# A change to a kernel

A Trainium2 kernel in raw Bass. Each change is traced through the code before it is run; then its result is given, and at the end why.

## The inputs

From the reference program:

~~~python
kernel_name = 'mk_dlrm_tower_d1_rec_r8_0f9653'
~~~

The reference program's inputs, by name, type and shape:

~~~text
dense_ctx: float32 [2048, 16]
ids: int32 [2048, 39]
tbl_0: float32 [125000, 16]
tbl_1: float32 [12500, 16]
tbl_2: float32 [1000, 16]
tbl_3: float32 [12500, 16]
tbl_4: float32 [12500, 16]
tbl_5: float32 [125000, 16]
tbl_6: float32 [125000, 16]
tbl_7: float32 [1250, 16]
tbl_8: float32 [1000, 16]
tbl_9: float32 [125000, 16]
tbl_10: float32 [1250, 16]
tbl_11: float32 [12500, 16]
tbl_12: float32 [12500, 16]
tbl_13: float32 [125000, 16]
tbl_14: float32 [1000, 16]
tbl_15: float32 [12500, 16]
tbl_16: float32 [1000, 16]
tbl_17: float32 [125000, 16]
tbl_18: float32 [1250, 16]
tbl_19: float32 [12500, 16]
tbl_20: float32 [1250, 16]
tbl_21: float32 [12500, 16]
tbl_22: float32 [1000, 16]
tbl_23: float32 [1250, 16]
tbl_24: float32 [1000, 16]
tbl_25: float32 [12500, 16]
tbl_26: float32 [125000, 16]
tbl_27: float32 [1250, 16]
tbl_28: float32 [1000, 16]
tbl_29: float32 [12500, 16]
tbl_30: float32 [125000, 16]
tbl_31: float32 [125000, 16]
tbl_32: float32 [1000, 16]
tbl_33: float32 [1250, 16]
tbl_34: float32 [1250, 16]
tbl_35: float32 [12500, 16]
tbl_36: float32 [1000, 16]
tbl_37: float32 [12500, 16]
tbl_38: float32 [125000, 16]
W_top1: float32 [272, 512]
b_top1: float32 [512]
W_top2: float32 [512, 256]
b_top2: float32 [256]
W_top3: float32 [256, 1]
L0_rec_W1: float32 [128, 39, 39]
L0_rec_b1: float32 [128]
L0_rec_W2: float32 [128, 128, 39]
L0_rec_b2: float32 [128]
~~~

## The kernel

This version passes the check below. Lines that stand in the diff are not repeated here, as marked.

~~~python
from contextlib import ExitStack
import concourse.bass as bass
from concourse import mybir
F32 = mybir.dt.float32
F32R = mybir.dt.float32r
I32 = mybir.dt.int32
ALU = mybir.AluOpType
ACT = mybir.ActivationFunctionType
AX = mybir.AxisListType
P = 128
M = 39
D = 16
S = 128
SHIFTS = (M + 1) // 2
PER = P // M
# ... lines 16 to 22 stand in the diff
RING = 5
SLOTS = QUAD * NB
ACT_BANKS = (0, 3, 5, 7)
BLOCKS = [min(BANK, M - BANK * n) for n in range(NB)]
ACT_BLOCKS = [BLOCKS[n] if n in ACT_BANKS else 0 for n in range(NB)]
DVE_BLOCKS = [0 if n in ACT_BANKS else BLOCKS[n] for n in range(NB)]
NA = sum(ACT_BLOCKS)
NF = sum(DVE_BLOCKS)
ACT_UPTO = [sum(ACT_BLOCKS[:n + 1]) for n in range(NB)]
DVE_UPTO = [sum(DVE_BLOCKS[:n + 1]) for n in range(NB)]
LEAVES = NA + 1
ADDS = 5
SETS = 4
LAG = 2
PAIR = 2 * D
QUADS = PAIR // QUAD
# ... lines 39 to 53 stand in the diff
        def sem(name):
            return ctx.enter_context(nc.semaphore(name))
        w2h = sb("w2h", [P, M * S], F32R)
        w2l = sb("w2l", [P, M * S], F32R)
        leaves = sb("leaves", [P, SETS, LEAVES, S])
        leaves_flat = leaves[:].rearrange("p a b c -> p (a b c)")
        w2f = leaves_flat[:, 0:M * S]
        w1c = sb("w1c", [P, KT, S])
        w1t = sb("w1t", [P, KT, S])
        ident = sb("ident", [P, P])
        b1c = sb("b1c", [P, 1])
        b2r = sb("b2r", [P, S])
# ... lines 66 to 72 stand in the diff
        x1h = sb("x1h", [P, 2, QUAD * P], F32R)
# ... lines 74 to 91 stand in the diff
        b_in = sem("b_in")
        mlp_in = sem("mlp_in")
# ... lines 94 to 106 stand in the diff
        x1_sum = sem("x1_sum")
        x1_set = sem("x1_set")
        high_set = sem("high_set")
        low_set = sem("low_set")
        z1q_set = sem("z1q_set")
        z1_set = sem("z1_set")
        bank_full = sem("bank_full")
        fma = sem("fma")
# ... lines 115 to 122 stand in the diff
        m_r1 = sem("m_r1")
        m_h2 = sem("m_h2")
# ... lines 125 to 133 stand in the diff
            if isinstance(v, int) and v <= 0:
                return
            eng.wait_ge(s, v)
        def iterations(eng, body):
            body(0, True, False)
# ... lines 139 to 148 stand in the diff
            sp.dma_start(w1t[0:KR, 1:KT, :], w1b[:, 1:KT, :]).then_inc(w1_in, 16)
            sp.dma_start(b1c[:, :], b1.rearrange("(p a) -> p a", a=1)).then_inc(b_in, 16)
            sp.dma_start(w2f, w2).then_inc(w2_in, 16)
            sp.dma_start(b2r[:, :], b2.rearrange("(a s) -> a s", a=1).broadcast_to([P, S])).then_inc(b_in, 16)
            sp.dma_start(wt1s[:, 0:2, :], wt1[0:2 * P, :].rearrange("(k p) n -> p k n", p=P)).then_inc(mlp_in, 16)
            sp.dma_start(wt1s[0:DN, 2, :], wt1[2 * P:2 * P + DN, :]).then_inc(mlp_in, 16)
            sp.dma_start(wt2s[:, :, :], wt2.rearrange("(k p) n -> p k n", p=P)).then_inc(mlp_in, 16)
# ... lines 156 to 171 stand in the diff
            pool.wait_ge(set_up, 1)
            pool.affine_select(out=ident[:, :], in_=ident[:, :], compare_op=ALU.not_equal, fill=1.0, base=0,
                               pattern=[[-1, P]], channel_multiplier=1).then_inc(set_up, 1)
            def gather(u, f0, f1):
                for f in range(f0, f1):
                    pool.indirect_dma_start(
                        out=emb[:, u, f * D:(f + 1) * D], out_offset=None, in_=tables[f],
                        in_offset=bass.IndirectOffsetOnAxis(ap=idx[:, u, f:f + 1], axis=0)).then_inc(gathered[u], 16)
            def body(it, first, last):
                for t in range(PAIR):
                    u, d = divmod(t, D)
                    ahead = 1 if d < EARLY else 2
                    blk = u + ahead
                    v = blk % 2
                    if not (last and blk > 1):
                        if d == EARLY:
                            wait(pool, idx_in[v], it, 16, 16 * (blk // 2 + 1))
                            wait(pool, x0_set, it, 2, blk - 1)
                    if d == D - 2:
                        wait(pool, z1q_set, it, QUADS, (u + 1) * 4)
                        wait(pool, z1_set, it, 2, u)
                        pool.tensor_tensor(z1q[:, u, 0:2, :], z1q[:, u, 0:2, :], z1q[:, u, 2:4, :], ALU.add).then_inc(z1h, 1)
                        wait(pool, z1h, it, 2, u + 1)
                        pool.tensor_tensor(z1q[:, u, 0, :], z1q[:, u, 0, :], z1q[:, u, 1, :], ALU.add).then_inc(z1_set, 1)
                    r = t % SETS
                    wait(pool, scaled, it, PAIR * NA, (t + 1) * NA)
                    wait(pool, fma, it, PAIR * NF, (t + 1) * NF)
                    steps = [(leaves[:, r, 0:8, :], leaves[:, r, 8:16, :]),
                             (leaves[:, r, 0:4, :], leaves[:, r, 4:8, :]),
                             (leaves[:, r, 0:2, :], leaves[:, r, 2:4, :]),
                             (leaves[:, r, 0, :], leaves[:, r, 1, :]),
                             (leaves[:, r, 0, :], leaves[:, r, 16, :])]
                    for k, (a, b) in enumerate(steps):
                        if k:
                            wait(pool, tree, it, PAIR * ADDS, t * ADDS + k)
                        pool.tensor_tensor(a, a, b, ALU.add).then_inc(tree, 1)
                    if not (last and blk > 1):
                        done = M - 15 if ahead == 2 else -15
                        gather(v, GATHERS[d] - done, GATHERS[d + 1] - done)
            pool.wait_ge(idx_in[0], 16)
            gather(0, 0, M)
            pool.wait_ge(idx_in[1], 16)
            gather(1, 0, 15)
            iterations(pool, body)
        @block.scalar
        def _(act):
            def arrange(it, u, blk):
                wait(act, gathered[u], it, 16 * M, 16 * M * (blk // 2 + 1))
                wait(act, fma, it, PAIR * NF, (blk - 1) * D * NF)
# ... lines 221 to 241 stand in the diff
                act.activation(x1f[:, q % 2, :], ps[:, X1, :], ACT.Relu, bias=b1c[:, :]).then_inc(x1_set, 1)
# ... lines 243 to 260 stand in the diff
                            wait(act, bank_full, it, PAIRB, t * NB + n + 1)
                        for k in range(ACT_BLOCKS[n]):
                            a = (ACT_UPTO[n - 1] if n else 0) + k
                            m = n * BANK + k
                            slot = LEAVES - 1 if a == 0 else a - 1
                            act.activation(leaves[:, r, slot, :], ps[:, n % RING, k * S:(k + 1) * S], ACT.Copy,
                                           scale=x0[:, u, d, m:m + 1]).then_inc(scaled, 1)
                        s = (t % QUAD) * NB + n
# ... lines 269 to 320 stand in the diff
                wait(dve, bank_full, it, PAIRB, (q - 1) * SLOTS)
# ... lines 322 to 328 stand in the diff
                blk, d = divmod(t, D)
# ... lines 330 to 336 stand in the diff
                    dve.scalar_tensor_tensor(out=acc, in0=total, scalar=0.0, in1=acc, op0=ALU.max,
                                             op1=ALU.add).then_inc(x2_set, 1)
            def body(it, first, last):
                for t in range(PAIR):
                    u, d = divmod(t, D)
                    r = t % SETS
                    for n in range(NB):
                        if DVE_BLOCKS[n]:
                            wait(dve, bank_full, it, PAIRB, t * NB + n + 1)
                        for k in range(DVE_BLOCKS[n]):
                            f = (DVE_UPTO[n - 1] if n else 0) + k
                            m = n * BANK + k
                            own = leaves[:, r, LEAVES - 2 + f % 2, :]
                            start = own
                            if f == 0:
                                start = b2r[:, :]
                            elif f == 1:
                                wait(dve, scaled, it, PAIR * NA, t * NA + 1)
                            else:
                                wait(dve, fma, it, PAIR * NF, t * NF + f - 1)
                            dve.scalar_tensor_tensor(out=own, in0=ps[:, n % RING, k * S:(k + 1) * S],
                                                     scalar=x0[:, u, d, m:m + 1], in1=start,
                                                     op0=ALU.mult, op1=ALU.add).then_inc(fma, 1)
                        s = (t % QUAD) * NB + n
# ... lines 361 to 366 stand in the diff
                            multiply(it, q, (s - 5) // 3)
                        if s == 31:
                            split_x1(it, q)
# ... lines 370 to 431 stand in the diff
                            wait(pe, low_set, it, QUADS, q)
                            wait(pe, high_set, it, QUADS, q)
                        g = t * NB + n - RING
                        tt, nn = divmod(g, NB)
                        if nn in ACT_BANKS:
                            wait(pe, scaled, it, PAIR * NA, tt * NA + ACT_UPTO[nn])
                        else:
                            wait(pe, fma, it, PAIR * NF, tt * NF + DVE_UPTO[nn])
                        par, at = (t // QUAD) % 2, (t % QUAD) * P
                        hi, lo = x1h[:, par, at:at + P], x1l[:, par, at:at + P]
                        w = slice(n * BANK * S, (n * BANK + BLOCKS[n]) * S)
                        dst = ps[:, n % RING, 0:BLOCKS[n] * S]
                        pe.matmul(dst, hi, w2h[:, w], start=True, stop=False)
                        pe.matmul(dst, hi, w2l[:, w], start=False, stop=False)
# ... lines 446 to 496 stand in the diff
    from concourse.bass_utils import run_bass_kernel_spmd
    a = {k: np.asarray(v) for k, v in inputs.items()}
# ... lines 499 to 509 stand in the diff
    }
    arrays = {n: np.ascontiguousarray(x) for n, x in arrays.items()}
    nc = bacc.Bacc("TRN2", target_bir_lowering=False, num_devices=1)
# ... lines 513 to 519 stand in the diff
~~~

## The check

Each version is built for the chip and then run in the instruction-level simulator with its race detector on. The run must end, and the outputs must be finite and agree with the reference within bounds. A version can fail by a data race, a semaphore race, a deadlock, NaN or inf, wrong values, a read of memory that it has not written, or a refusal by the build. The simulator fills memory that was never written with NaN and refuses most reads of bytes that still belong to an earlier tile. The race detector takes semaphore waits and drains, with what follows from them, as order. Queue order serves between TensorE's matmuls and transposes, except in the row-tile case below; on another engine it does not order a compute instruction's write after an earlier compute instruction's read, whatever the distance. It also counts as data races, when nothing orders them, two engines on one PSUM bank and 32-partition quadrant, reads included; two matmuls from different row tiles of one tiling mode into one bank and quadrant; and two Pool instructions in which different Q7 cores both read or both write the same 16 partitions, the cores being counted from each operand's start partition. A wait on an engine's compute instruction covers its earlier compute instructions. Most reads of SBUF or PSUM bytes last written under another tensor's name are refused, padding included.

## Change 1, to the kernel above

~~~diff
--- before.py
+++ after.py
@@ -16,7 +16,9 @@
 KT = -(-SHIFTS // PER)
 KR = PER * M
 WIDE = M + SHIFTS - 1
-WINS = PER - 1 + SHIFTS
+LOW = 64
+XR = LOW + WIDE
+USES = KT + 2
 QUAD = 4
 BANK = 4
 NB = -(-M // BANK)
@@ -39,15 +41,13 @@
 PAIRB = PAIR * NB
 EARLY = 9
 GATHERS = [(M - 15) * d // EARLY for d in range(EARLY + 1)] + [M - 15 + 15 * (d - EARLY) // (D - EARLY) for d in range(EARLY + 1, D + 1)]
-def cin_kernel(nc, tables, ids, dense_t, w1a, w1b, b1, w2, b2, wt1, bt1, wt2, bt2, wt3, out):
+def cin_kernel(nc, tables, ids, dense_t, sel, w1a, w1b, b1, w2, b2, wt1, bt1, wt2, bt2, wt3, out):
     B = ids.shape[0]
     NBLK = B // P
     ITERS = NBLK // 2
     DN = dense_t.shape[0]
     N1 = wt1.shape[1] // P
     N2 = wt2.shape[1] // P
-    CH = 512
-    NCH = B // CH
     with ExitStack() as ctx:
         def sb(name, shape, dt=F32):
             return ctx.enter_context(nc.sbuf_tensor(name, shape, dt))
@@ -66,7 +66,9 @@
         idx = sb("idx", [P, 2, M], I32)
         emb = sb("emb", [P, 2, M * D])
         x0 = sb("x0", [P, 2, D, WIDE])
-        win = sb("win", [P, QUAD, WINS * M])
+        xs = sb("xs", [XR, QUAD * P], F32R)
+        sels = sb("sels", [XR, (KT + 1) * KR], F32R)
+        self_ = sb("self", [XR, (KT + 1) * KR])
         fac = sb("fac", [P, 2, QUAD * P])
         pair = sb("pair", [P, KT, QUAD * P])
         x1f = sb("x1f", [P, 2, QUAD * P])
@@ -74,18 +76,16 @@
         x1l = sb("x1l", [P, 2, QUAD * P], F32R)
         z1q = sb("z1q", [P, 2, QUAD, P])
         z2p = sb("z2p", [P, 2, S])
-        z1 = sb("z1", [P, NBLK, P])
-        z2 = sb("z2", [P, NBLK, S])
         wt1s = sb("wt1s", [P, 3, N1 * P])
         wt2s = sb("wt2s", [P, N1, N2 * P])
         wt3s = sb("wt3s", [P, N2])
         bt1s = sb("bt1s", [P, N1])
         bt2s = sb("bt2s", [P, N2])
-        dts = sb("dts", [DN, B])
-        yrow = pair[0:1, :, :].rearrange("p a b -> p (a b)")[:, 0:B]
-        z2t = leaves_flat[:, 0:2 * CH].rearrange("p (a c) -> p a c", a=2)
-        h1 = leaves_flat[:, 2 * CH:(2 + 2 * N1) * CH].rearrange("p (a m c) -> p a m c", a=2, m=N1)
-        h2 = leaves_flat[:, (2 + 2 * N1) * CH:(2 + 2 * N1 + 2 * N2) * CH].rearrange("p (a m c) -> p a m c", a=2, m=N2)
+        dts = sb("dts", [DN, 2, P])
+        z2t = sb("z2t", [S, P])
+        h1 = sb("h1", [P, N1, P])
+        h2 = sb("h2", [P, N2, P])
+        yrow = sb("yrow", [1, 2, P])
         ps = ctx.enter_context(nc.psum_tensor("ps", [P, 8, 512], F32))
         TR, X1 = RING, RING + 2
         w1_in = sem("w1_in")
@@ -94,13 +94,18 @@
         w2_in = sem("w2_in")
         set_up = sem("set_up")
         w1_zero = sem("w1_zero")
+        xs_zero = sem("xs_zero")
         w1_sum = sem("w1_sum")
         w2_high = sem("w2_high")
         w2_low = sem("w2_low")
         idx_in = [sem("idx_in0"), sem("idx_in1")]
         gathered = [sem("gathered0"), sem("gathered1")]
         x0_set = sem("x0_set")
-        win_set = sem("win_set")
+        sel_in = sem("sel_in")
+        sel_set = sem("sel_set")
+        dense_in = [sem("dense_in0"), sem("dense_in1")]
+        hi0_set = sem("hi0_set")
+        lo0_set = sem("lo0_set")
         turned = sem("turned")
         fac_set = sem("fac_set")
         pair_set = sem("pair_set")
@@ -115,8 +120,6 @@
         scaled = sem("scaled")
         tree = sem("tree")
         x2_set = sem("x2_set")
-        z1_out = [sem("z1_out0"), sem("z1_out1")]
-        z2_out = [sem("z2_out0"), sem("z2_out1")]
         m_turn = sem("m_turn")
         m_z2t = sem("m_z2t")
         m_h1 = sem("m_h1")
@@ -125,9 +128,9 @@
         m_r2 = sem("m_r2")
         m_y = sem("m_y")
         m_yc = sem("m_yc")
-        y_out = sem("y_out")
+        y_out = [sem("y_out0"), sem("y_out1")]
         z1h = sem("z1h")
-        MLP_LOADS = 7
+        MLP_LOADS = 6
         block = ctx.enter_context(nc.Block())
         def wait(eng, s, it, per, k):
             v = it * per + k
@@ -139,10 +142,14 @@
             with eng.Fori(1, ITERS - 1) as it:
                 body(it, False, False)
             body(ITERS - 1, False, True)
+        out_rows = out.rearrange("(k b) a -> k (b a)", b=P)
         @block.sync
         def _(sp):
             for u in range(2):
                 sp.dma_start(idx[:, u, :], ids[u * P:(u + 1) * P, :]).then_inc(idx_in[u], 16)
+            sp.dma_start(self_[:, :], sel).then_inc(sel_in, 16)
+            for u in range(2):
+                sp.dma_start(dts[:, u, :], dense_t[:, u * P:(u + 1) * P]).then_inc(dense_in[u], 16)
             sp.dma_start(w1c[0:KR, :, :], w1a).then_inc(w1_in, 16)
             sp.wait_ge(w1_zero, 1)
             sp.dma_start(w1t[M:KR, 0, :], w1b[M:KR, 0, :]).then_inc(w1_in, 16)
@@ -156,16 +163,23 @@
             sp.dma_start(wt3s[:, :], wt3).then_inc(mlp_in, 16)
             sp.dma_start(bt1s[:, :], bt1).then_inc(mlp_in, 16)
             sp.dma_start(bt2s[:, :], bt2).then_inc(mlp_in, 16)
-            sp.dma_start(dts[:, :], dense_t).then_inc(mlp_in, 16)
             def body(it, first, last):
                 for u in range(2):
+                    if not first or u == 1:
+                        blk = u - 1
+                        v = blk % 2
+                        wait(sp, m_yc, it, 2, blk + 1)
+                        sp.dma_start(out_rows[bass.ds(it * 2 + blk, 1), :], yrow[0:1, v, :]).then_inc(y_out[v], 16)
+                        if not (last and u == 1):
+                            sp.dma_start(dts[:, v, :], dense_t[:, bass.ds((it * 2 + blk + 2) * P, P)]).then_inc(dense_in[v], 16)
                     if not last:
                         wait(sp, gathered[u], it, 16 * M, 16 * M)
                         sp.dma_start(idx[:, u, :], ids[bass.ds((it * 2 + u + 2) * P, P), :]).then_inc(idx_in[u], 16)
             iterations(sp, body)
-            sp.wait_ge(m_yc, NCH)
-            sp.dma_start(out.rearrange("b a -> a b"), yrow[:, :]).then_inc(y_out, 16)
-            sp.wait_ge(y_out, 16)
+            sp.wait_ge(m_yc, NBLK)
+            sp.dma_start(out_rows[NBLK - 1:NBLK, :], yrow[0:1, 1, :]).then_inc(y_out[1], 16)
+            for u in range(2):
+                sp.wait_ge(y_out[u], 16 * ITERS)
         @block.gpsimd
         def _(pool):
             pool.memset(ident[:, :], 0.0).then_inc(set_up, 1)
@@ -221,21 +235,13 @@
                 src = emb[:, u, :].rearrange("p (f d) -> p d f", d=D)
                 act.copy(x0[:, u, :, 0:M], src)
                 act.copy(x0[:, u, :, M:WIDE], src[:, :, 0:WIDE - M]).then_inc(x0_set, 1)
-            def windows(it, q, i):
-                blk, quad = divmod(q, 4)
-                if i == 0:
-                    wait(act, x0_set, it, 2, blk + 1)
-                    wait(act, turned, it, QUADS * (KT + 1), q * (KT + 1))
-                x = x0[:, blk % 2, quad * QUAD + i, 0:1]
-                row = [list(e) for e in x.ap][0]
-                src = [bass.AP(tensor=x.tensor, offset=x.offset, ap=[row, [step, n], [1, M]])
-                       for step, n in ((0, PER - 1), (1, SHIFTS))]
-                act.copy(win[:, i, 0:(PER - 1) * M].rearrange("p (k i) -> p k i", i=M), src[0]).then_inc(win_set, 1)
-                act.copy(win[:, i, (PER - 1) * M:].rearrange("p (k i) -> p k i", i=M), src[1]).then_inc(win_set, 1)
+            def high_x0(it, q):
+                wait(act, turned, it, QUADS * USES, q * USES + 1)
+                act.copy(xs[0:WIDE, :], ps[0:WIDE, TR + q * USES % 2, :]).then_inc(hi0_set, 1)
             def factor(it, q):
-                wait(act, turned, it, QUADS * (KT + 1), q * (KT + 1) + 1)
+                wait(act, turned, it, QUADS * USES, q * USES + 2)
                 wait(act, pair_set, it, QUADS * KT, (q - 1) * KT)
-                act.copy(fac[0:KR, q % 2, :], ps[0:KR, TR, :]).then_inc(fac_set, 1)
+                act.copy(fac[0:KR, q % 2, :], ps[0:KR, TR + (q * USES + 1) % 2, :]).then_inc(fac_set, 1)
             def relu_x1(it, q):
                 wait(act, x1_sum, it, QUADS, q + 1)
                 wait(act, z1q_set, it, QUADS, q - 1)
@@ -243,18 +249,22 @@
                 wait(act, x1_set, it, QUADS, q + 1)
                 wait(act, bank_full, it, PAIRB, (q - 1) * SLOTS)
                 act.copy(x1h[:, q % 2, :], x1f[:, q % 2, :]).then_inc(high_set, 1)
-            def keep_sums(it, blk):
-                u = blk % 2
-                wait(act, z1_set, it, 2, blk + 1)
-                act.dma_start(z1[:, bass.ds(it * 2 + blk, 1), :], z1q[:, u, 0:1, :]).then_inc(z1_out[u], 16)
-                wait(act, x2_set, it, PAIR, (blk + 1) * D)
-                act.dma_start(z2[:, bass.ds(it * 2 + blk, 1), :], z2p[:, u:u + 1, :]).then_inc(z2_out[u], 16)
+            def relu_h1(it, blk):
+                wait(act, m_h1, it, 2, blk + 1)
+                for m in range(N1):
+                    act.activation(h1[:, m, :], ps[:, X1, m * P:(m + 1) * P], ACT.Relu, bias=bt1s[:, m:m + 1]).then_inc(m_r1, 1)
+            def relu_h2(it, blk):
+                wait(act, m_h2, it, 2, blk + 1)
+                for m in range(N2):
+                    act.activation(h2[:, m, :], ps[:, X1, m * P:(m + 1) * P], ACT.Relu, bias=bt2s[:, m:m + 1]).then_inc(m_r2, 1)
+            def copy_y(it, blk):
+                wait(act, m_y, it, 2, blk + 1)
+                wait(act, y_out[blk % 2], it, 16, 16 * (blk // 2))
+                act.copy(yrow[0:1, blk % 2, :], ps[0:1, X1, 0:P]).then_inc(m_yc, 1)
             def body(it, first, last):
                 for t in range(PAIR):
                     u, d = divmod(t, D)
                     r = t % SETS
-                    if d == 3 and not (first and u == 0):
-                        keep_sums(it, u - 1)
                     wait(act, x2_set, it, PAIR, t - SETS + 1)
                     for n in range(NB):
                         if ACT_BLOCKS[n]:
@@ -269,52 +279,52 @@
                         q = t // QUAD + 1
                         if d == EARLY and n == 5 and not (last and u == 1):
                             arrange(it, (u + 1) % 2, u + 1)
-                        if s in range(26, 38, 3) and not (last and q + 1 >= QUADS):
-                            windows(it, q + 1, (s - 26) // 3)
+                        if s == 34 and not (last and q + 1 >= QUADS):
+                            high_x0(it, q + 1)
+                        if not (first and u == 0):
+                            if (q % 4, s) == (2, 0):
+                                relu_h1(it, u - 1)
+                            if (q % 4, s) == (2, 4):
+                                relu_h2(it, u - 1)
+                            if (q % 4, s) == (2, 8):
+                                copy_y(it, u - 1)
                         if last and q == QUADS:
                             continue
                         if s == 2:
                             factor(it, q)
                         if s == 30:
                             relu_x1(it, q)
+            act.wait_ge(sel_in, 16)
+            act.copy(sels[:, :], self_[:, :]).then_inc(sel_set, 1)
             act.wait_ge(w2_in, 16)
             act.copy(w2h[:, :], w2f).then_inc(w2_high, 1)
+            act.wait_ge(b_in, 32)
+            act.wait_ge(xs_zero, 1)
             arrange(0, 0, 0)
-            act.wait_ge(b_in, 32)
-            for i in range(QUAD):
-                windows(0, 0, i)
+            high_x0(0, 0)
             factor(0, 0)
-            for i in range(QUAD):
-                windows(0, 1, i)
+            high_x0(0, 1)
             relu_x1(0, 0)
             act.wait_ge(w2_low, 1)
+            act.wait_ge(mlp_in, 16 * MLP_LOADS)
             iterations(act, body)
-            keep_sums(ITERS - 1, 1)
-            def relu_h2(n):
-                for m in range(N2):
-                    act.wait_ge(m_h2, n * N2 + m + 1)
-                    if n >= 2:
-                        act.wait_ge(m_y, n - 1)
-                    act.activation(h2[:, n % 2, m, :], ps[:, TR + m, :], ACT.Relu, bias=bt2s[:, m:m + 1]).then_inc(m_r2, 1)
-            for n in range(NCH):
-                for m in range(N1):
-                    act.wait_ge(m_h1, n * N1 + m + 1)
-                    if n >= 2:
-                        act.wait_ge(m_h2, (n - 1) * N2)
-                    act.activation(h1[:, n % 2, m, :], ps[:, m, :], ACT.Relu, bias=bt1s[:, m:m + 1]).then_inc(m_r1, 1)
-                if n:
-                    relu_h2(n - 1)
-            relu_h2(NCH - 1)
+            relu_h1(ITERS - 1, 1)
+            relu_h2(ITERS - 1, 1)
+            copy_y(ITERS - 1, 1)
         @block.vector
         def _(dve):
             def multiply(it, q, t):
                 rows = KR if t < KT - 1 else (SHIFTS - PER * (KT - 1)) * M
-                wait(dve, turned, it, QUADS * (KT + 1), q * (KT + 1) + t + 2)
+                wait(dve, turned, it, QUADS * USES, q * USES + t + 3)
                 if t == 0:
                     wait(dve, fac_set, it, QUADS, q + 1)
                     wait(dve, x1_sum, it, QUADS, q)
-                dve.tensor_tensor(pair[0:rows, t, :], ps[0:rows, TR + (t + 1) % 2, :], fac[0:rows, q % 2, :],
+                dve.tensor_tensor(pair[0:rows, t, :], ps[0:rows, TR + (q * USES + t + 2) % 2, :], fac[0:rows, q % 2, :],
                                   ALU.mult).then_inc(pair_set, 1)
+            def low_x0(it, q):
+                wait(dve, hi0_set, it, QUADS, q + 1)
+                dve.tensor_tensor(xs[LOW:XR, :], ps[0:WIDE, TR + q * USES % 2, :], xs[0:WIDE, :].bitcast(F32),
+                                  ALU.subtract).then_inc(lo0_set, 1)
             def split_x1(it, q):
                 blk, quad = divmod(q, 4)
                 wait(dve, high_set, it, QUADS, q + 1)
@@ -322,7 +332,7 @@
                 dve.tensor_tensor(x1l[:, q % 2, :], x1f[:, q % 2, :], x1h[:, q % 2, :].bitcast(F32),
                                   ALU.subtract).then_inc(low_set, 1)
                 if quad == 0:
-                    wait(dve, z1_out[blk % 2], it, 16, 16 * (blk // 2))
+                    wait(dve, m_h1, it, 2, blk - 1)
                 dve.tensor_reduce(z1q[:, blk % 2, quad, :], x1f[:, q % 2, :].rearrange("p (d b) -> p b d", d=QUAD),
                                   AX.X, ALU.add).then_inc(z1q_set, 1)
             def finish(it, t):
@@ -330,7 +340,7 @@
                 wait(dve, tree, it, PAIR * ADDS, (t + 1) * ADDS)
                 total, acc = leaves[:, t % SETS, 0, :], z2p[:, blk % 2, :]
                 if d == 0:
-                    wait(dve, z2_out[blk % 2], it, 16, 16 * (blk // 2))
+                    wait(dve, m_turn, it, 2, blk - 1)
                     dve.tensor_scalar(acc, total, 0.0, None, ALU.max).then_inc(x2_set, 1)
                 else:
                     wait(dve, x2_set, it, PAIR, t)
@@ -361,6 +371,10 @@
                         q = t // QUAD + 1
                         if n == 5 and not (first and t < LAG):
                             finish(it, t - LAG)
+                        if s == 35 and not (last and q + 1 >= QUADS):
+                            low_x0(it, q + 1)
+                        if (q % 4, s) == (1, 35) and not (first and u == 0):
+                            copy_z2t(it, u - 1)
                         if last and q == QUADS:
                             continue
                         if s in range(5, 5 + 3 * KT, 3):
@@ -370,62 +384,100 @@
                 if last:
                     for t in range(PAIR - LAG, PAIR):
                         finish(it, t)
+            def copy_z2t(it, blk):
+                wait(dve, m_turn, it, 2, blk + 1)
+                dve.tensor_copy(z2t[:, :], ps[:, X1, 0:P]).then_inc(m_z2t, 1)
             dve.memset(w1t[0:KR, 0, :], 0.0).then_inc(w1_zero, 1)
+            dve.memset(xs[:, :].bitcast(F32), 0.0).then_inc(xs_zero, 1)
             dve.wait_ge(w1_in, 48)
             dve.tensor_tensor(w1c[0:KR, :, :], w1c[0:KR, :, :], w1t[0:KR, :, :], ALU.add).then_inc(w1_sum, 1)
             dve.wait_ge(w2_high, 1)
             dve.tensor_tensor(w2l[:, :], w2f, w2h[:, :].bitcast(F32), ALU.subtract).then_inc(w2_low, 1)
             dve.wait_ge(b_in, 32)
+            low_x0(0, 0)
             for t in range(KT):
                 multiply(0, 0, t)
+            low_x0(0, 1)
             split_x1(0, 0)
             iterations(dve, body)
-            def copy_y(n):
-                dve.wait_ge(m_y, n + 1)
-                dve.tensor_copy(yrow[0:1, n * CH:(n + 1) * CH], ps[0:1, X1, :]).then_inc(m_yc, 1)
-            dve.wait_ge(z2_out[0], 16 * ITERS)
-            dve.wait_ge(z2_out[1], 16 * ITERS)
-            for n in range(NCH):
-                dve.wait_ge(m_turn, n + 1)
-                if n >= 2:
-                    dve.wait_ge(m_h1, (n - 1) * N1)
-                dve.tensor_copy(z2t[:, n % 2, :], ps[:, 4, :]).then_inc(m_z2t, 1)
-                if n:
-                    copy_y(n - 1)
-            copy_y(NCH - 1)
+            copy_z2t(ITERS - 1, 1)
         @block.tensor
         def _(pe):
-            def turn(it, q, g):
+            def turn(it, q):
+                blk, quad = divmod(q, 4)
+                wait(pe, x0_set, it, 2, blk + 1)
+                wait(pe, pair_set, it, QUADS * KT, q * KT - 1)
+                for i in range(QUAD):
+                    mm = pe.transpose(ps[0:WIDE, TR + q * USES % 2, i * P:(i + 1) * P], x0[:, blk % 2, quad * QUAD + i, :],
+                                      ident[:, :])
+                mm.then_inc(turned, 1)
+            def select(it, q, g):
+                rows = KR if g < KT else (SHIFTS - PER * (KT - 1)) * M
                 if g == 0:
-                    wait(pe, win_set, it, QUADS * QUAD * 2, (q + 1) * QUAD * 2)
-                if g < 2:
-                    wait(pe, pair_set, it, QUADS * KT, (q - 1) * KT + KT - 1 + g)
+                    wait(pe, lo0_set, it, QUADS, q + 1)
+                    wait(pe, pair_set, it, QUADS * KT, q * KT)
                 elif g == 2:
                     wait(pe, fac_set, it, QUADS, q + 1)
-                else:
+                elif g > 2:
                     wait(pe, pair_set, it, QUADS * KT, q * KT + g - 2)
-                first = 0 if g == 0 else PER * g - 1
-                n = min(PER, WINS - first)
-                for i in range(QUAD):
-                    mm = pe.transpose(ps[0:n * M, TR + g % 2, i * P:(i + 1) * P], win[:, i, first * M:(first + n) * M],
-                                      ident[:, :])
-                mm.then_inc(turned, 1)
+                pe.matmul(ps[0:rows, TR + (q * USES + 1 + g) % 2, :], sels[:, g * KR:g * KR + rows], xs[:, :], start=True,
+                          stop=True).then_inc(turned, 1)
             def contract(it, q, t):
                 rows = KR if t < KT - 1 else (SHIFTS - PER * (KT - 1)) * M
                 wait(pe, pair_set, it, QUADS * KT, q * KT + t + 1)
                 if t == 0:
                     wait(pe, x1_set, it, QUADS, q)
+                    if q % 4 == 2:
+                        wait(pe, m_yc, it, 2, q // 4)
                 mm = pe.matmul(ps[:, X1, :], w1c[0:rows, t, :], pair[0:rows, t, :], start=(t == 0), stop=(t == KT - 1))
                 if t == KT - 1:
                     mm.then_inc(x1_sum, 1)
+            def turn_z2(it, blk):
+                wait(pe, x2_set, it, PAIR, (blk + 1) * D)
+                wait(pe, x1_set, it, QUADS, blk * 4 + 6)
+                pe.transpose(ps[:, X1, 0:P], z2p[:, blk % 2, :], ident[:, :]).then_inc(m_turn, 1)
+            def layer1(it, blk):
+                u = blk % 2
+                wait(pe, m_z2t, it, 2, blk + 1)
+                wait(pe, z1_set, it, 2, blk + 1)
+                wait(pe, dense_in[u], it, 16, 16 * (blk // 2 + 1))
+                zin = [(wt1s[:, 0, :], z1q[:, u, 0, :]), (wt1s[:, 1, :], z2t[:, :]), (wt1s[0:DN, 2, :], dts[:, u, :])]
+                for m in range(N1):
+                    for k, (w, x) in enumerate(zin):
+                        mm = pe.matmul(ps[:, X1, m * P:(m + 1) * P], w[:, m * P:(m + 1) * P], x, start=(k == 0), stop=(k == 2))
+                mm.then_inc(m_h1, 1)
+            def layer2(it, blk):
+                wait(pe, m_r1, it, 2 * N1, (blk + 1) * N1)
+                for m in range(N2):
+                    for k in range(N1):
+                        mm = pe.matmul(ps[:, X1, m * P:(m + 1) * P], wt2s[:, k, m * P:(m + 1) * P], h1[:, k, :],
+                                       start=(k == 0), stop=(k == N1 - 1))
+                mm.then_inc(m_h2, 1)
+            def layer3(it, blk):
+                wait(pe, m_r2, it, 2 * N2, (blk + 1) * N2)
+                for k in range(N2):
+                    mm = pe.matmul(ps[0:1, X1, 0:P], wt3s[:, k:k + 1], h2[:, k, :], start=(k == 0), stop=(k == N2 - 1))
+                mm.then_inc(m_y, 1)
             def body(it, first, last):
                 for t in range(PAIR):
+                    u = t // D
                     for n in range(NB):
                         s = (t % QUAD) * NB + n
                         q = t // QUAD + 1
+                        if s == 32 and not (last and q + 1 >= QUADS):
+                            turn(it, q + 1)
+                        if not (first and u == 0):
+                            if (q % 4, s) == (1, 33):
+                                turn_z2(it, u - 1)
+                            if (q % 4, s) == (1, 38):
+                                layer1(it, u - 1)
+                            if (q % 4, s) == (2, 2):
+                                layer2(it, u - 1)
+                            if (q % 4, s) == (2, 6):
+                                layer3(it, u - 1)
                         if not (last and q == QUADS):
                             if s in range(1, 1 + 3 * (KT + 1), 3):
-                                turn(it, q, (s - 1) // 3)
+                                select(it, q, (s - 1) // 3)
                             if s in range(10, 10 + 3 * KT, 3):
                                 contract(it, q, (s - 10) // 3)
                         if s == 0:
@@ -446,51 +498,21 @@
                         pe.matmul(dst, lo, w2h[:, w], start=False, stop=True).then_inc(bank_full, 1)
             pe.wait_ge(set_up, 2)
             pe.wait_ge(w1_sum, 1)
+            pe.wait_ge(sel_set, 1)
+            turn(0, 0)
             for g in range(KT + 1):
-                turn(0, 0, g)
-            for t in range(KT):
-                contract(0, 0, t)
+                select(0, 0, g)
+                if g > 1:
+                    contract(0, 0, g - 2)
+            contract(0, 0, KT - 1)
+            turn(0, 1)
             pe.wait_ge(w2_low, 1)
+            pe.wait_ge(mlp_in, 16 * MLP_LOADS)
             iterations(pe, body)
-            pe.wait_ge(x2_set, NBLK * D)
-            pe.wait_ge(mlp_in, 16 * MLP_LOADS)
-            for u in range(2):
-                pe.wait_ge(z1_out[u], 16 * ITERS)
-                pe.wait_ge(z2_out[u], 16 * ITERS)
-            def upper(n):
-                pe.wait_ge(m_r1, (n + 1) * N1)
-                for m in range(N2):
-                    if n:
-                        pe.wait_ge(m_r2, (n - 1) * N2 + m + 1)
-                    for k in range(N1):
-                        mm = pe.matmul(ps[:, TR + m, :], wt2s[:, k, m * P:(m + 1) * P], h1[:, n % 2, k, :],
-                                       start=(k == 0), stop=(k == N1 - 1))
-                    mm.then_inc(m_h2, 1)
-                pe.wait_ge(m_r2, (n + 1) * N2)
-                if n:
-                    pe.wait_ge(m_yc, n)
-                for k in range(N2):
-                    mm = pe.matmul(ps[0:1, X1, :], wt3s[:, k:k + 1], h2[:, n % 2, k, :], start=(k == 0), stop=(k == N2 - 1))
-                mm.then_inc(m_y, 1)
-            for n in range(NCH):
-                if n:
-                    pe.wait_ge(m_z2t, n)
-                for i in range(CH // P):
-                    mm = pe.transpose(ps[:, 4, i * P:(i + 1) * P], z2[:, n * (CH // P) + i, :], ident[:, :])
-                mm.then_inc(m_turn, 1)
-                pe.wait_ge(m_z2t, n + 1)
-                zin = [(wt1s[:, 0, :], z1[:, n * (CH // P):(n + 1) * (CH // P), :]),
-                       (wt1s[:, 1, :], z2t[:, n % 2, :]),
-                       (wt1s[0:DN, 2, :], dts[:, n * CH:(n + 1) * CH])]
-                for m in range(N1):
-                    if n:
-                        pe.wait_ge(m_r1, (n - 1) * N1 + m + 1)
-                    for k, (w, x) in enumerate(zin):
-                        mm = pe.matmul(ps[:, m, :], w[:, m * P:(m + 1) * P], x, start=(k == 0), stop=(k == 2))
-                    mm.then_inc(m_h1, 1)
-                if n:
-                    upper(n - 1)
-            upper(NCH - 1)
+            turn_z2(ITERS - 1, 1)
+            layer1(ITERS - 1, 1)
+            layer2(ITERS - 1, 1)
+            layer3(ITERS - 1, 1)
 def kernel(**inputs):
     import numpy as np
     import concourse.bacc as bacc
@@ -499,11 +521,14 @@
     i = np.tile(np.arange(M), PER)[:, None]
     k = (np.arange(KR) // M)[:, None] + PER * np.arange(KT)[None, :]
     j = (i + k) % M
-    i = np.broadcast_to(i, j.shape)
+    row = np.arange(XR)[:, None, None] % LOW
+    kk = np.concatenate([np.zeros((KR, 1), int), k], axis=1).T
+    sel = (row == kk[None] + i[:, 0]) * np.ones(1, np.float32)
     w1 = a["L0_rec_W1"].transpose(1, 2, 0)
     arrays = {f"tbl_{f}": a[f"tbl_{f}"] for f in range(M)}
     arrays |= {
-        "ids": a["ids"], "dense_t": a["dense_ctx"].T, "w1a": w1[i, j], "w1b": w1[j, i], "b1": a["L0_rec_b1"],
+        "ids": a["ids"], "dense_t": a["dense_ctx"].T, "sel": sel.reshape(XR, -1),
+        "w1a": w1[i, j], "w1b": w1[j, i], "b1": a["L0_rec_b1"],
         "w2": a["L0_rec_W2"].transpose(1, 2, 0).reshape(S, M * S), "b2": a["L0_rec_b2"],
         "wt1": a["W_top1"], "bt1": a["b_top1"].reshape(-1, P).T, "wt2": a["W_top2"],
         "bt2": a["b_top2"].reshape(-1, P).T, "wt3": a["W_top3"].reshape(-1, P).T,
@@ -513,7 +538,7 @@
     ap = {n: nc.dram_tensor(n, x.shape, mybir.dt.from_np(x.dtype), kind="ExternalInput").ap() for n, x in arrays.items()}
     out = nc.dram_tensor("y", (a["ids"].shape[0], 1), F32, kind="ExternalOutput").ap()
     tables = [ap[f"tbl_{f}"] for f in range(M)]
-    cin_kernel(nc, tables, *(ap[n] for n in ("ids", "dense_t", "w1a", "w1b", "b1", "w2", "b2", "wt1", "bt1", "wt2",
+    cin_kernel(nc, tables, *(ap[n] for n in ("ids", "dense_t", "sel", "w1a", "w1b", "b1", "w2", "b2", "wt1", "bt1", "wt2",
                                              "bt2", "wt3")), out)
     r = run_bass_kernel_spmd(nc, [arrays], core_ids=[0])
     return r.results[0]["y"]
~~~

### Trace

1. Hunks in order.
   - Constants: `WINS` goes; `LOW=64`, `XR=64+58=122`, `USES=KT+2=9` come (KT=7, KR=117, SLOTS=40, QUADS=8).
   - Signature gains `sel`; `CH`/`NCH` go.
   - Buffers: `win` becomes `xs`, `sels`, `self_`. Whole-batch `z1`, `z2`, `dts` and the aliases on `leaves` and `pair` become per-block `dts`, `z2t`, `h1`, `h2`, `yrow`.
   - Semaphores: `xs_zero`, `sel_in`, `sel_set`, `dense_in[2]`, `hi0_set`, `lo0_set` and `y_out[2]` come; `win_set`, `z1_out`, `z2_out` go; `MLP_LOADS` 7 to 6.
   - SP: loads of `sel` and `dts`, per-block stores of y.
   - ACT: `high_x0`, new `factor` bank, `relu_h1`, `relu_h2`, `copy_y` inside the body.
   - DVE: `low_x0`, `copy_z2t`, new `multiply` bank, new waits in `split_x1` and `finish`.
   - PE: `turn`, `select`, `turn_z2`, `layer1` to `layer3`, and a new prologue and epilogue.
   - Host: builds `sel`.

2. Host matrix. `i[:, 0]` has 117 entries and `kk` is (8,117), so `sel` is (122,8,117), reshaped to (122,936), which matches `self_`. Do selected rows reach unset data? k+i is at most 19+38=57 in the columns used; k=20 falls in columns 78 to 116 of the last group, cut by `rows`=78. Rows 58 to 63 of `xs` are zeroed by `dve.memset(xs[:, :].bitcast(F32), 0.0)`, and ACT waits for `xs_zero`. High plus low rows rebuild x0. Whether the builder accepts that bitcast memset as producer for an F32R matmul, the Trainium skill does not say.

3. `low_x0` operands: output partitions 64 to 121, inputs at partition 0, one from PSUM and one from SBUF. The skill's PSUM page allows one PSUM tensor input to VectorE, so this is legal. Space: `win` alone frees 13728 bytes; `xs` (2048), `sels` and `self_` (3744 each) and the small tiles add less than `win`, `z1`, `z2` and the old `dts` give back.

4. TR banks 5 and 6. Use number 9q+j sits in bank 5+(9q+j)%2.
   - `turn(q)` reuses the bank of use 9q-2, read by multiply t=5 of q-1; `pair_set` at 7q-1 covers it.
   - `select` g=0 follows use 9q-1: `pair_set` 7q.
   - g=1 follows use 9q, read by `high_x0` and `low_x0`: `lo0_set` q+1, whose DVE side waited for `hi0_set`.
   - g=2 waits `fac_set`; g=3 waits `pair_set` 7q+1, the read of use 9q+2.
   The consumers count 9q+1, 9q+2 and 9q+t+3 on `turned`. These agree, and 72 per iteration keeps the parity.

5. `xs` reuse. `high_x0(q)` waits `turned` 9q+1, after all of PE's selects of q-1, which themselves followed `lo0_set` q. `low_x0(q)` follows `hi0_set` q+1. Both overwrites are ordered.

6. `x0` is now read by PE. `arrange` for blk waits `fma` through block blk-2. Those FMAs followed `bank_full` of that block, issued after its last `turn`. Ordered. At t=11 `turn(4)` needs `x0_set` 2, set by ACT at t=9; no cycle.

7. Prologue. PE: turn 0, selects 0 to 7 with contract g-2 after each g>1, contract 6, turn 1. At g=2 contract 0 waits `pair_set` 1, which needs `turned` 3, posted by select g=1. At g=7 contract 5 waits `pair_set` 6, which needs `turned` 8, posted by select g=6. `turn(0,1)` gives `turned` 10, and `high_x0(0,1)` waits 10. It runs through.

8. SP counts. In iteration it, u=0 waits `m_yc` 2it, stores row 2it-1 and reloads `dts[:,1]` for block 2it+1; u=1 waits 2it+1 and loads block 2it+2. `layer1` with blk=-1 waits `dense_in[1]` at 16*it; with blk=0, `dense_in[0]` at 16*(it+1). `copy_y` waits `y_out` for the preceding store of its half. Each `y_out` totals 16*ITERS. The copy of y comes at t=4 and the idx need at t=9, so SP does not hold Pool in a cycle. The remaining MLP loads number 2+1+1+1+1=6.

9. Bank X1 (7) shared by x1 and the MLP, in the body. At u=0, q=1, s=33 `turn_z2(it,-1)` waits `x2_set` 32it+0 and `x1_set` 8it+(-4+6)=8it+2. Relus of q=0 and q=1 give 2; q=1 runs at s=30. Satisfied. At u=1, q=5 it waits 8it+6, given by relus 0 to 5. Then `copy_z2t` (s=35), `layer1` (s=38), `relu_h1` (2,0), `layer2` (2,2), `relu_h2` (2,4), `layer3` (2,6), `copy_y` (2,8), each gated by the previous semaphore. `contract` t=0 of q=2 or 6 at s=10 waits `m_yc` 2it+q//4. No overlap on the bank.

10. Reuse of `z2t`, `h1`, `h2`, `z1q` and `z2p`: `m_turn`, `m_h1` and `m_h2` each follow PE's earlier reader; `split_x1` waits `m_h1` blk-1 and `finish` waits `m_turn` blk-1, both meaning blocks through blk-2. These close.

11. The epilogue uses the same functions with blk=1. Does `turn_z2(ITERS - 1, 1)` find its counts? `x2_set` needs 32(ITERS-1)+32, which DVE reaches through the `if last` finishes. The second line is `wait(pe, x1_set, it, QUADS, blk * 4 + 6)`: v = 8(ITERS-1)+10 = 8*ITERS+2.

12. Supply of `x1_set`. Its printed increment is the one in `relu_x1`, one per q, and `contract` (`x1_set` q) and `relu_x1` itself (q+1) rely on exactly that rate. Calls: `relu_x1(0, 0)` gives 1; each non-last body runs q=1 to 8, adding 8(ITERS-1); the last body meets `if last and q == QUADS: continue` before `if s == 30`, so it runs q=1 to 7, adding 7. Total 1+8(ITERS-1)+7 = 8*ITERS.
   With ITERS=2 the wait is 18 against a final 16. `wait` only skips v<=0; it caps nothing.

13. Consequence. PE stops at its last `turn_z2`, so `m_turn` never reaches 2*ITERS. DVE stays in `copy_z2t(ITERS-1,1)`, ACT in `relu_h1(ITERS-1,1)`, and SP in `sp.wait_ge(m_yc, NBLK)`. Nothing remaining can raise `x1_set`, because ACT's epilogue has no `relu_x1`.

14. Weighing. The body's banks and buffers close under their waits. The bitcast memset leaves a small doubt about the build. The epilogue wait asks for two x1 relus beyond the last block, on every schedule, so the forecast is a run that never ends.

Verdict before the run: it deadlocks (chance of passing: 3 in 100).

### Result

The version deadlocked.

~~~text
DeadlockException: Deadlock detected!
simulate(): machine quiescent with 14 timeline(s) still parked — deadlock:
  The program has branches, so an instruction said to be still to come may never run.
  Core 0: PE is stuck at I-18698 (Matmult, kernel.py:438): x1_set (Sem125) is 64 and must be >= 66. Everything found on this core that adds to it has run; ACT I-5044 (Activation, kernel.py:248) is the last in program order.
  Core 0: ACT is stuck at I-5148 (Activation, kernel.py:255): m_h1 (Sem137) is 15 and must be >
~~~

## Trying a fix

Step 12 found it: PE's `x1_set` stands at 64 = 8*ITERS with ITERS=8, while the last `turn_z2` asks 8*7+10 = 66. ACT's `m_h1` at 15 follows, its line cut after `>`. The repair must cap the request at QUADS, the last relu on the bank.

~~~diff
--- before.py
+++ after.py
@@ -435,5 +435,5 @@
             def turn_z2(it, blk):
                 wait(pe, x2_set, it, PAIR, (blk + 1) * D)
-                wait(pe, x1_set, it, QUADS, blk * 4 + 6)
+                wait(pe, x1_set, it, QUADS, min(blk * 4 + 6, QUADS))
                 pe.transpose(ps[:, X1, 0:P], z2p[:, blk % 2, :], ident[:, :]).then_inc(m_turn, 1)
             def layer1(it, blk):
~~~

The body calls keep 8it+2 and 8it+6. The epilogue now asks for 64, which the relu of q=7 in the last body supplies, and that relu is the last x1 reader of bank X1. The later epilogue counts are met too: `m_z2t` 16, `z1_set` 16, `dense_in[1]` 128 and `y_out[1]` 112 before the final store. What remains is a race or a wrong value that the deadlock hid, such as one around `xs` or the new MLP tiles. Chance of passing: 85 in 100.

The patched version passed the check.

The run confirms that capping the wait lets the epilogue finish, with no race and with outputs within bounds in the simulator; the patched version was not run on a chip. It cures the fault and leaves the body's two targets as they were. The phrase "the last relu on the bank" in the try is false: `relu_h1` and `relu_h2` read X1 later, and the capped count covers the last x1 relu.

## Why change 1 failed

A wait for a count above the semaphore's final total never passes; the message and the code give this rule. Before the change PE's epilogue had no `x1_set` wait: its transposes wrote bank 4 behind `pe.wait_ge(x2_set, NBLK * D)`. The skill's hang-debugging page lists unsatisfiable semaphore waits as a hang cause, so a chip would be expected to hang too (not run).

The trace in hindsight. Steps 11 and 12 decided it, and their counts hold: the target of the epilogue's wait lies two above what the `relu_x1` calls supply. Step 12 took ITERS=2 as an illustration; the gap is the same for the run's ITERS. Step 13 foresaw the stalls of PE and ACT.

The doubt in steps 2 and 14 about the bitcast memset is settled as far as the build and the simulator go: the patched version keeps that memset and passed. Step 12 took the rate of `x1_set` from its one printed increment, and the message agrees that nothing further adds to it. The run showed no second fault behind the first.

To carry over. When a per-block helper moves into a pipelined loop and is also called once after it, evaluate each wait target for that last call and compare it with the semaphore's final total, leaving out of that total the increments that the last iteration skips.
